# A change to a kernel

A Trainium2 kernel in raw Bass. Each change is traced through the code before it is run; then its result is given, and at the end why.

## The inputs

The reference program's inputs, by name, type and shape:

~~~text
r_dense_features: float32 [512, 128]
ids: int32 [512, 26]
tbl_0: float32 [1250, 128]
tbl_1: float32 [1000, 128]
tbl_2: float32 [1250, 128]
tbl_3: float32 [1250, 128]
tbl_4: float32 [12500, 128]
tbl_5: float32 [1250, 128]
tbl_6: float32 [125000, 128]
tbl_7: float32 [1000, 128]
tbl_8: float32 [12500, 128]
tbl_9: float32 [1250, 128]
tbl_10: float32 [1250, 128]
tbl_11: float32 [1250, 128]
tbl_12: float32 [12500, 128]
tbl_13: float32 [1000, 128]
tbl_14: float32 [12500, 128]
tbl_15: float32 [12500, 128]
tbl_16: float32 [1000, 128]
tbl_17: float32 [12500, 128]
tbl_18: float32 [1250, 128]
tbl_19: float32 [1000, 128]
tbl_20: float32 [1250, 128]
tbl_21: float32 [1000, 128]
tbl_22: float32 [12500, 128]
tbl_23: float32 [1000, 128]
tbl_24: float32 [1250, 128]
tbl_25: float32 [1000, 128]
W_top1: float32 [607, 512]
b_top1: float32 [512]
W_top2: float32 [512, 256]
b_top2: float32 [256]
W_top3: float32 [256, 1]
~~~

## The kernel

This version passes the check below.

~~~python
from contextlib import ExitStack
import numpy as np
import concourse.bass as bass
from concourse import mybir
F32 = mybir.dt.float32
F32R = mybir.dt.float32r
I32 = mybir.dt.int32
ALU = mybir.AluOpType
ACT = mybir.ActivationFunctionType
TABLES = 26
FEATURES = TABLES + 1
SLOTS = 32
COLUMNS = 14
PAIR_PARTS = 4
HOT = (0, 2, 3, 1, 7, 13, 16, 19, 21, 23, 25)
HOT_PARTS = (10, 10, 10, 8, 8, 8, 8, 8, 8, 8, 8)
STEPS = ((0, 8, 2), (0, 0, 8), (1, 8, 2), (1, 0, 8), (2, 8, 2), (2, 0, 8)) + tuple((n, 0, 8) for n in range(3, len(HOT)))
STEP_PARTS = 8
GATHERED = tuple(i for i in range(TABLES) if i not in HOT)
UNIT, BLOCK = 32, 64
TOGETHER = 4
GROUPS = len(GATHERED) // TOGETHER
SINGLE = len(GATHERED) % TOGETHER
UNITS_PER_TILE = 4
PASSES = 1 + UNITS_PER_TILE
GATHERS = PASSES * GROUPS
TURN_EARLY = {5 + p: p for p in range(9)}
EARLY = len(TURN_EARLY)
WARM = (4, 4, 4, 2)
FEATURE_OF = (0, *(1 + i for i in HOT), *(1 + i for i in GATHERED))
def pair_places():
    for k in range(4):
        for g in range(SLOTS):
            for i in range(PAIR_PARTS):
                c = 4 * i + k
                if g >= FEATURES or c >= COLUMNS:
                    yield 32 * k + g, i, None, False
                elif c + 1 <= g <= c + 13:
                    yield 32 * k + g, i, (c, g), False
                elif c + COLUMNS < FEATURES and g != c + COLUMNS:
                    yield 32 * k + g, i, (min(g, c + COLUMNS), max(g, c + COLUMNS)), True
                else:
                    yield 32 * k + g, i, None, False
FREE_ROWS = ((27, 5, 0, 4), (59, 5, 0, 4), (91, 5, 0, 3), (123, 3, 0, 3), (64, 64, 3, 1))
def dense_places():
    return [(p, i) for row, rows, part, parts in FREE_ROWS for p in range(row, row + rows) for i in range(part, part + parts)]
def pieces():
    whole = [(n * BLOCK, BLOCK) for n in range(7)]
    return whole + [(7 * BLOCK, UNIT), (7 * BLOCK + UNIT, UNIT)]
PIECES = pieces()
def pieces_through(sample):
    return sum(first + count <= sample for first, count in PIECES)
def pass_of(u):
    return PASSES * (u // UNITS_PER_TILE) + 1 + u % UNITS_PER_TILE
def dlrm_program(nc, ids, gathered_tables, hot_ids, hot_tables, dense_t, w_pairs, w_again, w2, columns, last_rows, late_rows, y):
    dim, batch = dense_t.shape
    P = 128
    tiles, units, blocks = batch // P, batch // UNIT, batch // BLOCK
    tile_blocks, quads = P // BLOCK, BLOCK // 4
    hidden1, hidden2 = w_pairs.shape[2], w2.shape[1]
    n1, n2 = hidden1 // P, hidden2 // P
    n_hot = len(HOT)
    table_ring, ids_ring, rows_ring = 5, 5, 9
    passes = tiles * PASSES
    n_steps = len(STEPS)
    hot_list = [(n, c) for n, (of, first, count) in enumerate(STEPS) for c in range(count)]
    act_share = [i for i, (n, c) in enumerate(hot_list) if c == 5]
    assert GROUPS == SINGLE == 3 and hidden1 == 512 and 1 + n_hot + len(GATHERED) == FEATURES
    with ExitStack() as ctx:
        def sbuf(name, shape, dt=F32):
            return ctx.enter_context(nc.sbuf_tensor(name, shape, dt))
        def psum(name, shape):
            return ctx.enter_context(nc.psum_tensor(name, shape, F32))
        def sem(name):
            return ctx.enter_context(nc.semaphore(name))
        ids_sb = sbuf("ids_sb", [P, tiles + 1, GATHERS], I32)
        row_at = sbuf("row_at", [P, tiles, GATHERS], I32)
        rows = sbuf("rows", [P, rows_ring, GROUPS, dim])
        dense_sb = sbuf("dense_sb", [P, batch])
        features_t = sbuf("features_t", [P, batch, SLOTS])
        pairs = sbuf("pairs", [P, 2, 2, PAIR_PARTS, P])
        late_sb = sbuf("late_sb", [P, PAIR_PARTS], I32)
        w_pairs_sb = sbuf("w_pairs_sb", [P, PAIR_PARTS, hidden1])
        w_again_sb = sbuf("w_again_sb", [P, PAIR_PARTS, hidden1])
        w2_sb = sbuf("w2_sb", [P, n1, hidden2])
        b1_sb = sbuf("b1_sb", [P, n1])
        last_rows_sb = sbuf("last_rows_sb", [P, 2, hidden2])
        hidden1_t = sbuf("hidden1_t", [P, n1, P])
        biased2 = sbuf("biased2", [P, hidden2])
        weighed2 = sbuf("weighed2", [P, 2, hidden2])
        ones = sbuf("ones", [1, P])
        y_columns = sbuf("y_columns", [P, tiles])
        y_rows = sbuf("y_rows", [tiles, P])
        ident = sbuf("ident", [P, P])
        row_ids = sbuf("row_ids", [P, 2, max(HOT_PARTS)])
        hot_ids_sb = sbuf("hot_ids_sb", [P, ids_ring, batch], I32)
        table_sb = sbuf("table_sb", [P, table_ring, STEP_PARTS * dim])
        table_hi = sbuf("table_hi", [P, 3, STEP_PARTS * dim], F32R)
        table_lo = sbuf("table_lo", [P, 3, STEP_PARTS * dim], F32R)
        distance = sbuf("distance", [P, 2, batch])
        one_hot = sbuf("one_hot", [P, 2, STEP_PARTS, batch], F32R)
        turn_ps = psum("turn_ps", [P, 2, 512])
        gram_ps = psum("gram_ps", [P, 2, quads, 2 * SLOTS])
        layer1_ps = psum("layer1_ps", [P, 512])
        layer2_ps = psum("layer2_ps", [P, 512])
        ids_in, dense_in, rows_found = sem("ids_in"), sem("dense_in"), sem("rows_found")
        hot_ids_in = [sem(f"hot_ids_in{n}") for n in range(n_hot)]
        hot_in = [sem(f"hot_in{n}") for n in range(n_steps)]
        weights_in, pair_weights_in = sem("weights_in"), sem("pair_weights_in")
        w_summed, start_zeroed = sem("w_summed"), sem("start_zeroed")
        ones_made = sem("ones_made")
        ident_zeroed, ident_made, row_ids_made = sem("ident_zeroed"), sem("ident_made"), sem("row_ids_made")
        hi_made, hi_banked, lo_made, distance_made = sem("hi_made"), sem("hi_banked"), sem("lo_made"), sem("distance_made")
        one_hot_dve, one_hot_act = sem("one_hot_dve"), sem("one_hot_act")
        step_used, hot_placed = sem("step_used"), sem("hot_placed")
        dense_joined = [sem(f"dense_joined{t}") for t in range(tiles)]
        rows_in = [sem(f"rows_in{p}") for p in range(passes)]
        first_ids_in = sem("first_ids_in")
        last_rows_in = sem("last_rows_in")
        turned, placed = sem("turned"), sem("placed")
        dense_placed = sem("dense_placed")
        gram_done, pairs_act, pairs_dve, folded = sem("gram_done"), sem("pairs_act"), sem("pairs_dve"), sem("folded")
        layer1_done, layer1_out = sem("layer1_done"), sem("layer1_out")
        layer2_done, layer2_biased = sem("layer2_done"), sem("layer2_biased")
        y_out, y_turned, y_copied, y_stored = sem("y_out"), sem("y_turned"), sem("y_copied"), sem("y_stored")
        n_pair_loads, n_other_loads = 2, 4
        first_gathered = 1 + n_hot
        flat_features = features_t[:, :, :].rearrange("p b s -> p (b s)")
        def samples_of(p):
            t, h = p // PASSES, p % PASSES - 1
            return (t * P, P) if h < 0 else (t * P + h * UNIT, UNIT)
        def pass_columns(p):
            first, size = samples_of(p)
            slots_of = slice(first_gathered, first_gathered + SINGLE) if size == P else slice(first_gathered + SINGLE, FEATURES)
            return features_t[:, first:first + size, slots_of]
        def turned_pass(p):
            first, size = samples_of(p)
            return turn_ps[:, p % 2, 0:P * GROUPS].rearrange("p (b s) -> p b s", b=size)
        last_turned = turn_ps[:, passes % 2, 0:UNIT * TOGETHER].rearrange("p (b s) -> p b s", s=TOGETHER)
        def pair_block(n, j, k):
            count = len(range(k, COLUMNS, 4))
            first, size = PIECES[n]
            b, nq = first % P + j, size // 4
            at = 2 * COLUMNS * (j % 2)
            src = gram_ps[32 * j:32 * j + FEATURES, n % 2, 0:nq, at:at + 2 * COLUMNS].rearrange("p q (h c) -> p q h c", h=2)
            src = src[:, :, :, k:k + 4 * (count - 1) + 1:4].rearrange("p q h i -> p h i q")
            return pairs[32 * k:32 * k + FEATURES, first // P % 2, :, 0:count, b:b + 4 * (nq - 1) + 1:4], src
        def quadrants_of_act(n):
            return (0,) if n == 7 else (0, 1)
        def hot_bank(n):
            return gram_ps[:, (n + n_hot) % 2, 0:quads // 2, :].rearrange("p q c -> p (q c)")
        banks = [layer1_ps[:, :], layer2_ps[:, :], gram_ps[:, 0, quads // 2:, :].rearrange("p q c -> p (q c)")]
        banked = [(n, c, min(count - c, 4)) for n, (of, first, count) in enumerate(STEPS) for c in range(0, count, 4)]
        def banked_before(n):
            return len([at for at in banked if at[0] < n])
        def columns_of(c, count):
            return slice(c * dim, (c + count) * dim)
        def row_id(n, c):
            of, first, count = STEPS[n]
            return row_ids[:, int(HOT_PARTS[of] != STEP_PARTS), first + c:first + c + 1]
        def last_of_table(n):
            return n + 1 == n_steps or STEPS[n + 1][0] != STEPS[n][0]
        def steps_through(table):
            return len([at for at in STEPS if at[0] <= table])
        def one_hot_at(i):
            n, c = hot_list[i]
            return one_hot[:, n % 2, c, :]
        def parts_made(n, of_act):
            return len([i for i, (m, c) in enumerate(hot_list) if m < n and (i in act_share) == of_act])
        layer1_at = [layer1_ps[:, m * P:(m + 1) * P] for m in range(n1)]
        layer2_at = [layer2_ps[:, h * hidden2:(h + 1) * hidden2] for h in range(2)]
        spare = gram_ps[:, 1, quads // 2:quads // 2 + 2, :].rearrange("p q c -> p (q c)")
        last_layer1_at = [layer1_ps[:, 0:P], turn_ps[:, 0, 0:P], turn_ps[:, 1, 0:P], spare]
        y_rows_at = layer1_ps[0:tiles, P:2 * P]
        def table_of(n):
            of, first, count = STEPS[n]
            at = (sum(HOT_PARTS[:of]) + first) * dim
            return hot_tables[:, at:at + count * dim]
        with nc.Block() as block:
            @block.sync
            def _(sp):
                sp.dma_start(ids_sb[:, 0:2, :], ids[:, 0:2, :]).then_inc(first_ids_in, 16)
                for n, (of, first, count) in enumerate(STEPS):
                    if n == 2:
                        sp.wait_ge(hot_in[0], 16)
                    if of != STEPS[n - 1][0] or n == 0:
                        if of >= ids_ring:
                            sp.wait_ge(one_hot_dve, parts_made(steps_through(of - ids_ring), False))
                            sp.wait_ge(one_hot_act, parts_made(steps_through(of - ids_ring), True))
                        sp.dma_start(hot_ids_sb[:, of % ids_ring, :], hot_ids[of:of + 1, :].broadcast_to([P, batch])).then_inc(hot_ids_in[of], 16)
                    if n >= table_ring:
                        sp.wait_ge(lo_made, banked_before(n - table_ring + 1))
                    if n >= 2:
                        sp.dma_start(table_sb[:, n % table_ring, 0:count * dim], table_of(n)).then_inc(hot_in[n], 16)
                    if n == 3:
                        sp.dma_start(ids_sb[:, 2:, :], ids[:, 2:, :]).then_inc(ids_in, 16)
                sp.dma_start(dense_sb[:, :], dense_t).then_inc(dense_in, 16)
                sp.dma_start(w_pairs_sb[:, :, :], w_pairs).then_inc(pair_weights_in, 16)
                sp.dma_start(w_again_sb[:, :, :], w_again).then_inc(pair_weights_in, 16)
                sp.dma_start(w2_sb[:, :, :], w2.rearrange("(c p) n -> p c n", p=P)).then_inc(weights_in, 16)
                sp.dma_start(last_rows_sb[:, :, :], last_rows.broadcast_to([P, 2, hidden2])).then_inc(weights_in, 16)
                sp.dma_start(b1_sb[:, :], columns).then_inc(weights_in, 16)
                sp.dma_start(late_sb[:, :], late_rows).then_inc(weights_in, 16)
                def join_dense(t):
                    at = 0
                    for row, rows, part, parts in FREE_ROWS:
                        sp.dma_start(pairs[row:row + rows, t % 2, 0, part:part + parts, :],
                                     dense_t[at:at + rows * parts, t * P:(t + 1) * P].rearrange("(r i) b -> r i b", i=parts)
                                     ).then_inc(dense_joined[t], 16)
                        at += rows * parts
                sp.wait_ge(start_zeroed, 4)
                join_dense(0)
                join_dense(1)
                for t in range(tiles - 2):
                    sp.wait_ge(layer1_done, (t + 1) * n1)
                    join_dense(t + 2)
                sp.wait_ge(y_copied, 1)
                sp.dma_start(y.rearrange("(t p) o -> t (p o)", p=P), y_rows[:, :]).then_inc(y_stored, 16)
                sp.wait_ge(y_stored, 16)
            @block.gpsimd
            def _(pool):
                nc.gpsimd.memset(ident[:, :], 0.0).then_inc(ident_zeroed, 1)
                for kind, parts in enumerate((STEP_PARTS, max(HOT_PARTS))):
                    nc.gpsimd.iota(row_ids[:, kind, 0:parts], pattern=[[1, parts]], base=0, channel_multiplier=parts,
                                   allow_small_or_imprecise_dtypes=True).then_inc(row_ids_made, 1)
                pool.wait_ge(ident_zeroed, 1)
                nc.gpsimd.affine_select(out=ident[:, :], in_=ident[:, :], compare_op=ALU.not_equal, fill=1.0,
                                        base=0, pattern=[[-1, P]], channel_multiplier=1).then_inc(ident_made, 1)
                for t in range(tiles):
                    pool.wait_ge(rows_found, 1 + min(t, 1))
                    for h in range(PASSES):
                        p = PASSES * t + h
                        if rows_ring <= p < rows_ring + EARLY:
                            pool.wait_ge(step_used, [n for n, early in TURN_EARLY.items() if early == p - rows_ring][0] + 1)
                        elif p >= rows_ring + EARLY:
                            pool.wait_ge(turned, p - rows_ring - EARLY + 1)
                        for m in range(GROUPS):
                            at = h * GROUPS + m
                            pool.indirect_dma_start(rows[:, p % rows_ring, m, :], None, gathered_tables,
                                                    bass.IndirectOffsetOnAxis(ap=row_at[:, t, at:at + 1], axis=0)
                                                    ).then_inc(last_rows_in if t == tiles - 1 and at == GATHERS - 1
                                                               else rows_in[p], 16)
            @block.scalar
            def _(act):
                act.dma_start(table_sb[:, 0, 0:STEPS[0][2] * dim], table_of(0)).then_inc(hot_in[0], 16)
                act.dma_start(table_sb[:, 1, :], table_of(1)).then_inc(hot_in[1], 16)
                def place_pass(p):
                    if p >= EARLY:
                        act.wait_ge(turned, p - EARLY + 1)
                    else:
                        act.wait_ge(step_used, [n for n, early in TURN_EARLY.items() if early == p][0] + 1)
                    act.copy(pass_columns(p), turned_pass(p)).then_inc(placed, 1)
                def place_last_pass():
                    p, most = passes - 1, TOGETHER * (GROUPS - 1)
                    act.wait_ge(turned, p - EARLY + 1)
                    act.copy(pass_columns(p)[:, :, 0:most], turned_pass(p)[:, :, 0:most]).then_inc(placed, 1)
                    act.wait_ge(turned, p - EARLY + 2)
                    act.copy(pass_columns(p)[:, :, most:], last_turned).then_inc(placed, 1)
                def act_part(n):
                    at = [hot_list[i][0] for i in act_share].index(n)
                    return at, act_share[at]
                def distance_part(n):
                    of = STEPS[n][0]
                    at, i = act_part(n)
                    act.wait_ge(hot_ids_in[of], 16)
                    if at >= 2:
                        act.wait_ge(one_hot_act, at - 1)
                    nc.scalar.activation(distance[:, at % 2, :], hot_ids_sb[:, of % ids_ring, :], ACT.Abs, scale=-1.0,
                                         bias=row_id(*hot_list[i])).then_inc(distance_made, 1)
                def one_hot_part(n):
                    at, i = act_part(n)
                    if n >= 2:
                        act.wait_ge(step_used, n - 1)
                    act.wait_ge(distance_made, at + 1)
                    nc.scalar.activation(one_hot_at(i), distance[:, at % 2, :], ACT.Relu, scale=-1.0,
                                         bias=1.0).then_inc(one_hot_act, 1)
                def high_part(n):
                    act.wait_ge(hot_in[n], 16)
                    if n >= 3:
                        act.wait_ge(step_used, n - 2)
                    own = columns_of(0, STEPS[n][2])
                    nc.scalar.activation(table_hi[:, n % 3, own], table_sb[:, n % table_ring, own], ACT.Copy).then_inc(hi_made, 1)
                def bank_high(n):
                    for at, (step, c, count) in enumerate(banked):
                        if step == n:
                            if at >= 3:
                                act.wait_ge(lo_made, at - 2)
                            act.wait_ge(hi_made, n + 1)
                            nc.scalar.activation(banks[at % 3][:, 0:count * dim], table_hi[:, n % 3, columns_of(c, count)].bitcast(F32),
                                                 ACT.Copy).then_inc(hi_banked, 1)
                def copy_whole(n):
                    of = STEPS[n][0]
                    act.wait_ge(step_used, n + 1)
                    for first, end in ((0, BLOCK), (BLOCK, batch)) if of == n_hot - 1 else ((0, batch),):
                        act.copy(features_t[:, first:end, 1 + of], hot_bank(of)[:, first:end]).then_inc(hot_placed, 1)
                high_part(0)
                bank_high(0)
                high_part(1)
                bank_high(1)
                act.wait_ge(row_ids_made, 2)
                distance_part(1)
                one_hot_part(1)
                high_part(2)
                bank_high(2)
                high_part(3)
                bank_high(3)
                for n in range(2, n_steps):
                    if STEPS[n][2] == STEP_PARTS:
                        one_hot_part(n)
                    if last_of_table(n - 1):
                        copy_whole(n - 1)
                    if n + 2 < n_steps:
                        high_part(n + 2)
                    if n + 1 < n_steps and STEPS[n + 1][2] == STEP_PARTS:
                        distance_part(n + 1)
                    if n + 2 < n_steps:
                        bank_high(n + 2)
                    if n - 1 in TURN_EARLY:
                        place_pass(TURN_EARLY[n - 1])
                copy_whole(n_steps - 1)
                place_pass(TURN_EARLY[n_steps - 1])
                place_pass(pass_of(7))
                def pairs_of_act(n, quadrants=(0, 1)):
                    act.wait_ge(gram_done, n + 1)
                    for j in quadrants:
                        for k in range(4):
                            last = act.copy(*pair_block(n, j, k))
                    if j == quadrants_of_act(n)[-1]:
                        last.then_inc(pairs_act, 1)
                def layer1_relu(t, at):
                    if t >= 1:
                        act.wait_ge(layer2_done, t)
                    for m in range(n1):
                        if t < tiles - 1:
                            act.wait_ge(layer1_done, (t + 1) * n1)
                        else:
                            act.wait_ge(layer1_done, t * n1 + m + 1)
                        nc.scalar.activation(hidden1_t[:, m, :], at[m], ACT.Relu, bias=b1_sb[:, m:m + 1]).then_inc(layer1_out, 1)
                act.wait_ge(weights_in, 16 * n_other_loads)
                pairs_of_act(0)
                pairs_of_act(1)
                place_pass(PASSES * 2)
                place_pass(pass_of(8))
                pairs_of_act(2)
                place_pass(pass_of(9))
                layer1_relu(0, layer1_at)
                pairs_of_act(3)
                place_pass(pass_of(10))
                pairs_of_act(4)
                place_pass(pass_of(11))
                layer1_relu(1, layer1_at)
                place_pass(PASSES * 3)
                pairs_of_act(5, (0,))
                place_pass(pass_of(12))
                place_pass(pass_of(13))
                pairs_of_act(5, (1,))
                pairs_of_act(6, (0,))
                place_pass(pass_of(14))
                pairs_of_act(6, (1,))
                pairs_of_act(7, (0,))
                place_last_pass()
                layer1_relu(2, layer1_at)
                pairs_of_act(8)
                layer1_relu(tiles - 1, last_layer1_at)
                act.wait_ge(y_turned, 1)
                act.copy(y_rows[:, :], y_rows_at).then_inc(y_copied, 1)
            @block.vector
            def _(dve):
                nc.vector.memset(features_t[:, 0:batch // 2, FEATURES:SLOTS], 0.0).then_inc(start_zeroed, 1)
                dve.wait_ge(first_ids_in, 16)
                nc.vector.tensor_tensor(row_at[:, 0, :], ids_sb[:, 1, :], ids_sb[:, 0, :], ALU.add).then_inc(rows_found, 1)
                nc.vector.memset(features_t[:, batch // 2:, FEATURES:SLOTS], 0.0).then_inc(start_zeroed, 1)
                dve.wait_ge(row_ids_made, 2)
                def find_other_rows():
                    dve.wait_ge(ids_in, 16)
                    starts = ids_sb[:, 0:1, :].broadcast_to([P, tiles - 1, GATHERS])
                    nc.vector.tensor_tensor(row_at[:, 1:, :], ids_sb[:, 2:, :], starts, ALU.add).then_inc(rows_found, 1)
                def low_pieces(n, pieces):
                    for at in [at for at, (step, c, count) in enumerate(banked) if step == n][pieces]:
                        step, c, count = banked[at]
                        own = columns_of(c, count)
                        dve.wait_ge(hi_banked, at + 1)
                        nc.vector.tensor_tensor(table_lo[:, n % 3, own], table_sb[:, n % table_ring, own],
                                                banks[at % 3][:, 0:count * dim], ALU.subtract).then_inc(lo_made, 1)
                first_piece, second_piece = slice(0, 1), slice(1, None)
                for i, (n, c) in enumerate(hot_list):
                    of = STEPS[n][0]
                    if c == 0:
                        dve.wait_ge(hot_ids_in[of], 16)
                        if n >= 2:
                            dve.wait_ge(step_used, n - 1)
                    if i not in act_share:
                        nc.vector.tensor_scalar(one_hot_at(i), hot_ids_sb[:, of % ids_ring, :], row_id(n, c),
                                                None, ALU.is_equal).then_inc(one_hot_dve, 1)
                    if n == 0 and c == 1:
                        low_pieces(0, first_piece)
                    if n == 1 and c == 2:
                        low_pieces(1, first_piece)
                    if n == 1 and c == 4:
                        low_pieces(1, second_piece)
                    if n == 3 and c == 0:
                        find_other_rows()
                    if n == n_steps - 1 and c in (1, 4):
                        nc.vector.memset(pairs[:, c // 4, :, :, :], 0.0).then_inc(start_zeroed, 1)
                    if n + 1 < n_steps and n > 0:
                        if c == (7 if n == 1 else min(2, STEPS[n][2] - 1)):
                            low_pieces(n + 1, first_piece)
                        if c == (7 if n == 1 else min(6, STEPS[n][2] - 1)):
                            low_pieces(n + 1, second_piece)
                dve.wait_ge(dense_in, 16)
                nc.vector.tensor_copy(features_t[:, :, 0], dense_sb[:, :]).then_inc(dense_placed, 1)
                dve.wait_ge(pair_weights_in, 16 * n_pair_loads)
                for n in range(PAIR_PARTS):
                    nc.vector.tensor_tensor(w_pairs_sb[:, n, :], w_pairs_sb[:, n, :], w_again_sb[:, n, :], ALU.add).then_inc(w_summed, 1)
                def pairs_of_dve(n):
                    dve.wait_ge(gram_done, n + 1)
                    for j in [j for j in range(4) if j not in quadrants_of_act(n)]:
                        for k in range(4):
                            last = nc.vector.tensor_copy(*pair_block(n, j, k))
                    last.then_inc(pairs_dve, 1)
                def fold(n):
                    dve.wait_ge(pairs_act, n + 1)
                    dve.wait_ge(pairs_dve, n + 1)
                    first, size = PIECES[n]
                    dve.wait_ge(dense_joined[first // P], 16 * len(FREE_ROWS))
                    b = first % P
                    both = pairs[:, first // P % 2, :, :, b:b + size]
                    late = late_sb[:, :].rearrange("p (i o) -> p i o", o=1).broadcast_to([P, PAIR_PARTS, size])
                    nc.vector.copy_predicated(both[:, 0], late, both[:, 1]).then_inc(folded, 1)
                def score(t):
                    dve.wait_ge(layer2_done, t + 1)
                    biased = layer2_at[t % 2]
                    if t < tiles - 1:
                        nc.vector.tensor_tensor(biased2[:, :], layer2_at[t % 2], last_rows_sb[:, 0, :], ALU.add).then_inc(layer2_biased, 1)
                        dve.wait_ge(layer2_biased, t + 1)
                        biased = biased2[:, :]
                    nc.vector.scalar_tensor_tensor(weighed2[:, t % 2, :], biased, 0.0, last_rows_sb[:, 1, :], ALU.max, ALU.mult,
                                                   accum_out=y_columns[:, t:t + 1]).then_inc(y_out, 1)
                nc.vector.memset(ones[:, :], 1.0).then_inc(ones_made, 1)
                dve.wait_ge(weights_in, 16 * n_other_loads)
                pairs_of_dve(0)
                pairs_of_dve(1)
                fold(0)
                fold(1)
                pairs_of_dve(2)
                fold(2)
                pairs_of_dve(3)
                fold(3)
                score(0)
                pairs_of_dve(4)
                fold(4)
                pairs_of_dve(5)
                fold(5)
                score(1)
                pairs_of_dve(6)
                pairs_of_dve(7)
                fold(6)
                fold(7)
                pairs_of_dve(8)
                fold(8)
                score(2)
                score(3)
            @block.tensor
            def _(pe):
                def turn_pass(p):
                    if p >= 2:
                        pe.wait_ge(placed, p - 1)
                    pe.wait_ge(rows_in[p], 16 * GROUPS)
                    wide = P // samples_of(p)[1]
                    for m in range(GROUPS):
                        out = turned_pass(p)[:, :, m * wide:(m + 1) * wide].rearrange("p b s -> p s b")
                        last = nc.tensor.transpose(out, rows[:, p % rows_ring, m, :], ident[:, :])
                    if p >= EARLY:
                        last.then_inc(turned, 1)
                def turn_last_pass():
                    p = passes - 1
                    pe.wait_ge(placed, p - 1)
                    pe.wait_ge(rows_in[p], 16 * (GROUPS - 1))
                    for m in range(GROUPS - 1):
                        out = turned_pass(p)[:, :, m * TOGETHER:(m + 1) * TOGETHER].rearrange("p b s -> p s b")
                        last = nc.tensor.transpose(out, rows[:, p % rows_ring, m, :], ident[:, :])
                    last.then_inc(turned, 1)
                    pe.wait_ge(placed, p)
                    pe.wait_ge(last_rows_in, 16)
                    nc.tensor.transpose(last_turned.rearrange("p b s -> p s b"), rows[:, p % rows_ring, GROUPS - 1, :], ident[:, :]).then_inc(turned, 1)
                def products(n):
                    first, size = PIECES[n]
                    if n < 2:
                        pe.wait_ge(dense_placed, 1)
                        pe.wait_ge(hot_placed, n_hot + n)
                    pe.wait_ge(placed, pass_of((first + size) // UNIT - 1) + 1 + (first + size == batch))
                    if n >= 2:
                        pe.wait_ge(pairs_act, n - 1)
                        pe.wait_ge(pairs_dve, n - 1)
                    for q in range(size // 4):
                        for h in range(2):
                            b = first + q * 4 + 2 * h
                            last = nc.tensor.matmul(gram_ps[64 * h:64 * h + SLOTS + FEATURES, n % 2, q, 0:4 * COLUMNS],
                                                    flat_features[:, b * SLOTS:b * SLOTS + SLOTS + FEATURES],
                                                    features_t[:, b:b + 2, 0:2 * COLUMNS], start=True, stop=True)
                    last.then_inc(gram_done, 1)
                def layer1_pairs(t, m, at):
                    pe.wait_ge(folded, pieces_through((t + 1) * P))
                    for i in range(PAIR_PARTS):
                        last = nc.tensor.matmul(at[m], w_pairs_sb[:, i, m * P:(m + 1) * P], pairs[:, t % 2, 0, i, :],
                                                start=(i == 0), stop=(i == PAIR_PARTS - 1))
                    last.then_inc(layer1_done, 1)
                def layer1(t, parts):
                    if t >= 1:
                        pe.wait_ge(layer1_out, t * n1)
                    for m in parts:
                        layer1_pairs(t, m, layer1_at)
                def layer2(t):
                    if t >= 1:
                        pe.wait_ge(layer2_biased, t)
                    for i in range(n1):
                        if t == tiles - 1:
                            pe.wait_ge(layer1_out, t * n1 + i + 1)
                        elif i == 0:
                            pe.wait_ge(layer1_out, (t + 1) * n1)
                        last = nc.tensor.matmul(layer2_at[t % 2], hidden1_t[:, i, :], w2_sb[:, i, :],
                                                start=(i == 0 and t < tiles - 1), stop=(i == n1 - 1))
                    last.then_inc(layer2_done, 1)
                def last_bias():
                    pe.wait_ge(layer2_biased, tiles - 1)
                    pe.wait_ge(weights_in, 16 * n_other_loads)
                    pe.wait_ge(ones_made, 1)
                    nc.tensor.matmul(layer2_at[(tiles - 1) % 2], ones[:, :], last_rows_sb[0:1, 0, :], start=True, stop=False)
                pe.wait_ge(ident_made, 1)
                for copies in WARM:
                    idents = ident[:, :].rearrange("p (o c) -> p o c", o=1).broadcast_to([P, copies, P])
                    nc.tensor.matmul(turn_ps[:, 1, 0:copies * P], ident[:, :], idents, start=True, stop=True)
                for i, (n, c) in enumerate(hot_list):
                    of, first, count = STEPS[n]
                    if c == STEP_PARTS - 2 and n in TURN_EARLY:
                        turn_pass(TURN_EARLY[n])
                    if c == 0 and of >= 2:
                        pe.wait_ge(hot_placed, of - 1)
                    if c == 0:
                        pe.wait_ge(hi_made, n + 1)
                    if c % 4 == 0:
                        pe.wait_ge(lo_made, banked.index((n, c, min(count - c, 4))) + 1)
                    if i in act_share:
                        pe.wait_ge(one_hot_act, act_share.index(i) + 1)
                    else:
                        pe.wait_ge(one_hot_dve, i + 1 - len([a for a in act_share if a < i]))
                    own = columns_of(c, 1)
                    begins, ends = n == 0 or of != STEPS[n - 1][0], last_of_table(n)
                    nc.tensor.matmul(hot_bank(of), table_hi[:, n % 3, own], one_hot_at(i),
                                     start=(begins and c == 0), stop=False)
                    last = nc.tensor.matmul(hot_bank(of), table_lo[:, n % 3, own], one_hot_at(i),
                                            start=False, stop=(ends and c == count - 1))
                    if c == count - 1:
                        last.then_inc(step_used, 1)
                turn_pass(pass_of(7))
                products(0)
                products(1)
                turn_pass(PASSES * 2)
                turn_pass(pass_of(8))
                products(2)
                turn_pass(pass_of(9))
                pe.wait_ge(w_summed, PAIR_PARTS)
                layer1(0, (0, 1, 2, 3))
                products(3)
                turn_pass(pass_of(10))
                layer2(0)
                products(4)
                layer1(1, (0, 1))
                turn_pass(pass_of(11))
                layer1(1, (2, 3))
                turn_pass(PASSES * 3)
                products(5)
                turn_pass(pass_of(12))
                layer2(1)
                turn_pass(pass_of(13))
                products(6)
                turn_pass(pass_of(14))
                layer1(2, (0,))
                products(7)
                layer1(2, (1, 2))
                turn_last_pass()
                layer1(2, (3,))
                products(8)
                layer2(2)
                for m in range(n1):
                    layer1_pairs(tiles - 1, m, last_layer1_at)
                last_bias()
                layer2(tiles - 1)
                pe.wait_ge(y_out, tiles)
                nc.tensor.transpose(y_rows_at, y_columns[:, :], ident[:, :]).then_inc(y_turned, 1)
def kernel(**inputs):
    import numpy as _np
    import concourse.bacc as _bacc
    from concourse import mybir as _mybir
    from concourse.bass_utils import run_bass_kernel_spmd as _run
    nc = _bacc.Bacc("TRN2", target_bir_lowering=False, num_devices=1)
    arrays = {}
    def give(name, a):
        a = _np.ascontiguousarray(a)
        arrays[f"in_{name}"] = a
        return nc.dram_tensor(f"in_{name}", a.shape, _mybir.dt.from_np(a.dtype), kind="ExternalInput").ap()
    w1 = _np.asarray(inputs["W_top1"])
    dim = inputs["r_dense_features"].shape[1]
    pair_row = {}
    for a in range(FEATURES):
        for b in range(a + 1, FEATURES):
            pair_row[a, b] = dim + len(pair_row)
    w_pairs = _np.zeros((128, PAIR_PARTS, w1.shape[1]), w1.dtype)
    late_rows = _np.zeros((128, PAIR_PARTS), _np.int32)
    for p, i, pair, late in pair_places():
        late_rows[p, i] = late
        if pair is not None:
            w_pairs[p, i] = w1[pair_row[tuple(sorted(FEATURE_OF[s] for s in pair))]]
    w_again = _np.zeros_like(w_pairs)
    for d, (p, i) in enumerate(dense_places()):
        w_pairs[p, i] = w1[d]
        w_again[p, i] = w1[dim + len(pair_row) + d]
    columns = _np.asarray(inputs["b_top1"]).reshape(-1, 128).T
    last_rows = _np.stack([_np.asarray(inputs[n]).reshape(-1) for n in ("b_top2", "W_top3")])[None]
    tables = [_np.asarray(inputs[f"tbl_{i}"]) for i in range(TABLES)]
    ids = _np.asarray(inputs["ids"])
    single = ids[:, list(GATHERED[:SINGLE])].reshape(-1, 128, SINGLE).transpose(1, 0, 2)
    by_unit = ids[:, list(GATHERED[SINGLE:])].reshape(-1, UNITS_PER_TILE, UNIT, GROUPS, TOGETHER)
    by_unit = by_unit.transpose(4, 2, 0, 1, 3).reshape(128, -1, UNITS_PER_TILE * GROUPS)
    starts = _np.cumsum([0] + [tables[i].shape[0] for i in GATHERED])[:-1].astype(_np.int32)
    single_starts = _np.tile(starts[None, :SINGLE], (128, 1))
    unit_starts = _np.tile(_np.repeat(starts[SINGLE:].reshape(GROUPS, TOGETHER).T, UNIT, axis=0), UNITS_PER_TILE)
    table_starts = _np.concatenate([single_starts, unit_starts], axis=1).astype(_np.int32)
    hot_tables = []
    for i, parts in zip(HOT, HOT_PARTS):
        padded = _np.zeros((128 * parts, dim), w1.dtype)
        padded[:tables[i].shape[0]] = tables[i]
        hot_tables.append(padded.reshape(128, parts * dim))
    args = [
        give("ids", _np.concatenate([table_starts[:, None], _np.concatenate([single, by_unit], axis=2)], axis=1)),
        give("gathered_tables", _np.concatenate([tables[i] for i in GATHERED])),
        give("hot_ids", ids.T[list(HOT)]),
        give("hot_tables", _np.concatenate(hot_tables, axis=1)),
        give("dense_t", _np.asarray(inputs["r_dense_features"]).T),
        give("w_pairs", w_pairs),
        give("w_again", w_again),
        give("w2", inputs["W_top2"]),
        give("columns", columns),
        give("last_rows", last_rows),
        give("late_rows", late_rows),
    ]
    y = nc.dram_tensor("y", (inputs["ids"].shape[0], 1), _mybir.dt.float32, kind="ExternalOutput").ap()
    dlrm_program(nc, *args, y)
    r = _run(nc, [arrays], core_ids=[0])
    return r.results[0]["y"]
~~~

## The check

Each version is built for the chip and then run in the instruction-level simulator with its race detector on. The run must end, and the outputs must be finite and agree with the reference within bounds. A version can fail by a data race, a semaphore race, a deadlock, NaN or inf, wrong values, a read of memory that it has not written, or a refusal by the build. The simulator fills memory that was never written with NaN and refuses most reads of bytes that still belong to an earlier tile.

## Change 1, to the kernel above

~~~diff
--- before.py
+++ after.py
@@ -12,9 +12,9 @@
 SLOTS = 32
 COLUMNS = 14
 PAIR_PARTS = 4
-HOT = (0, 2, 3, 1, 7, 13, 16, 19, 21, 23, 25)
-HOT_PARTS = (10, 10, 10, 8, 8, 8, 8, 8, 8, 8, 8)
-STEPS = ((0, 8, 2), (0, 0, 8), (1, 8, 2), (1, 0, 8), (2, 8, 2), (2, 0, 8)) + tuple((n, 0, 8) for n in range(3, len(HOT)))
+HOT = (0, 2, 3, 5, 1, 7, 13, 16, 19, 21, 23, 25)
+HOT_PARTS = (10, 10, 10, 10, 8, 8, 8, 8, 8, 8, 8, 8)
+STEPS = tuple(step for n, parts in enumerate(HOT_PARTS) for step in ((n, 8, 2), (n, 0, 8)) if parts == 10 or step[1] == 0)
 STEP_PARTS = 8
 GATHERED = tuple(i for i in range(TABLES) if i not in HOT)
 UNIT, BLOCK = 32, 64
@@ -23,8 +23,8 @@
 SINGLE = len(GATHERED) % TOGETHER
 UNITS_PER_TILE = 4
 PASSES = 1 + UNITS_PER_TILE
-GATHERS = PASSES * GROUPS
-TURN_EARLY = {5 + p: p for p in range(9)}
+GATHERS = SINGLE + UNITS_PER_TILE * GROUPS
+TURN_EARLY = {5 + p: p for p in range(11)}
 EARLY = len(TURN_EARLY)
 WARM = (4, 4, 4, 2)
 FEATURE_OF = (0, *(1 + i for i in HOT), *(1 + i for i in GATHERED))
@@ -65,7 +65,7 @@
     n_steps = len(STEPS)
     hot_list = [(n, c) for n, (of, first, count) in enumerate(STEPS) for c in range(count)]
     act_share = [i for i, (n, c) in enumerate(hot_list) if c == 5]
-    assert GROUPS == SINGLE == 3 and hidden1 == 512 and 1 + n_hot + len(GATHERED) == FEATURES
+    assert GROUPS == 3 and SINGLE > 0 and hidden1 == 512 and 1 + n_hot + len(GATHERED) == FEATURES
     with ExitStack() as ctx:
         def sbuf(name, shape, dt=F32):
             return ctx.enter_context(nc.sbuf_tensor(name, shape, dt))
@@ -133,9 +133,11 @@
             first, size = samples_of(p)
             slots_of = slice(first_gathered, first_gathered + SINGLE) if size == P else slice(first_gathered + SINGLE, FEATURES)
             return features_t[:, first:first + size, slots_of]
+        def gathers_of(p):
+            return SINGLE if samples_of(p)[1] == P else GROUPS
         def turned_pass(p):
             first, size = samples_of(p)
-            return turn_ps[:, p % 2, 0:P * GROUPS].rearrange("p (b s) -> p b s", b=size)
+            return turn_ps[:, p % 2, 0:P * gathers_of(p)].rearrange("p (b s) -> p b s", b=size)
         last_turned = turn_ps[:, passes % 2, 0:UNIT * TOGETHER].rearrange("p (b s) -> p b s", s=TOGETHER)
         def pair_block(n, j, k):
             count = len(range(k, COLUMNS, 4))
@@ -234,8 +236,8 @@
                             pool.wait_ge(step_used, [n for n, early in TURN_EARLY.items() if early == p - rows_ring][0] + 1)
                         elif p >= rows_ring + EARLY:
                             pool.wait_ge(turned, p - rows_ring - EARLY + 1)
-                        for m in range(GROUPS):
-                            at = h * GROUPS + m
+                        for m in range(gathers_of(p)):
+                            at = m if h == 0 else SINGLE + (h - 1) * GROUPS + m
                             pool.indirect_dma_start(rows[:, p % rows_ring, m, :], None, gathered_tables,
                                                     bass.IndirectOffsetOnAxis(ap=row_at[:, t, at:at + 1], axis=0)
                                                     ).then_inc(last_rows_in if t == tiles - 1 and at == GATHERS - 1
@@ -319,7 +321,6 @@
                         place_pass(TURN_EARLY[n - 1])
                 copy_whole(n_steps - 1)
                 place_pass(TURN_EARLY[n_steps - 1])
-                place_pass(pass_of(7))
                 def pairs_of_act(n, quadrants=(0, 1)):
                     act.wait_ge(gram_done, n + 1)
                     for j in quadrants:
@@ -339,7 +340,6 @@
                 act.wait_ge(weights_in, 16 * n_other_loads)
                 pairs_of_act(0)
                 pairs_of_act(1)
-                place_pass(PASSES * 2)
                 place_pass(pass_of(8))
                 pairs_of_act(2)
                 place_pass(pass_of(9))
@@ -465,9 +465,9 @@
                 def turn_pass(p):
                     if p >= 2:
                         pe.wait_ge(placed, p - 1)
-                    pe.wait_ge(rows_in[p], 16 * GROUPS)
+                    pe.wait_ge(rows_in[p], 16 * gathers_of(p))
                     wide = P // samples_of(p)[1]
-                    for m in range(GROUPS):
+                    for m in range(gathers_of(p)):
                         out = turned_pass(p)[:, :, m * wide:(m + 1) * wide].rearrange("p b s -> p s b")
                         last = nc.tensor.transpose(out, rows[:, p % rows_ring, m, :], ident[:, :])
                     if p >= EARLY:
@@ -552,10 +552,8 @@
                                             start=False, stop=(ends and c == count - 1))
                     if c == count - 1:
                         last.then_inc(step_used, 1)
-                turn_pass(pass_of(7))
                 products(0)
                 products(1)
-                turn_pass(PASSES * 2)
                 turn_pass(pass_of(8))
                 products(2)
                 turn_pass(pass_of(9))
~~~

### Trace

1. The hunks, in order.
- Constants: `HOT` gains table 5, `HOT_PARTS` gains a 10, and `STEPS` is generated.
- `GATHERS` becomes `SINGLE + UNITS_PER_TILE * GROUPS`; `TURN_EARLY` covers 11 passes.
- The assert is relaxed to `GROUPS == 3 and SINGLE > 0`.
- New `gathers_of(p)`; `turned_pass` width follows it (`turn_ps`).
- Pool gather loop: count and `at` index into `row_at`, `rows`, `rows_in`.
- ACT: `place_pass(pass_of(7))` and `place_pass(PASSES * 2)` removed (`placed`).
- PE `turn_pass`: wait threshold and transpose count.
- PE: `turn_pass(pass_of(7))` and `turn_pass(PASSES * 2)` removed.

2. Shapes. `HOT` has 12 entries and `GATHERED` has 14, so GROUPS = 3, SINGLE = 2, and 1 + 12 + 14 = 27 = FEATURES. Four batch tiles give 20 passes. GATHERS = 2 + 12 = 14. The host concatenates `single` (2 wide) with `by_unit` (12 wide), which is 14, and `table_starts` is 2 + 12 as well. Both operands of the add into `row_at` are 14 wide. This closes. Table 5 has 1250 rows, so it fits in 1280 rows.

3. Gather index. For h = 0, `at` is 0, 1. For h = 1 it is 2 + 0 + m = 2..4. For h = 4 it is 2 + 9 + m = 11..13. The last, 13, equals GATHERS - 1, so on tile 3 only that gather increments `last_rows_in`. `rows_in[19]` then reaches 32, and `turn_last_pass` waits `16 * (GROUPS - 1)` = 32. Full passes make two gathers, reach 32, and wait 16 * 2. Closed by `gathers_of(p)` appearing at both ends.

4. Steps generated. Tables 0..3 have ten parts: steps 0 (0,8,2), 1 (0,0,8), 2 (1,8,2), 3 (1,0,8), 4 (2,8,2), 5 (2,0,8), 6 (3,8,2), 7 (3,0,8). Tables 4..11 are steps 8..15 with eight parts. n_steps = 16. Step 6 now has count 2, where every step from 5 on had count 8 before.

5. PSUM banks. `hot_bank(of)` uses (of + 12) % 2, so table 11 uses half 1 and table 10 half 0. `products(0)` waits `hot_placed` 12: eleven copies of tables 0..10 plus the first part of table 11. `products(1)` waits 13, the last part. Half 1 is therefore rewritten only after table 11 has been copied. `banks[2]` is in half 0, and its final DVE read is covered by the `lo_made` waits before the last hot matmuls. This closes.

6. Step 6 in the low-part pipeline. On DVE at n = 6, both `min(2, STEPS[n][2] - 1)` and `min(6, STEPS[n][2] - 1)` are 1, so both pieces of step 7 are made at c = 1, as at steps 2 and 4. At n = 5, the second slice of step 6's single piece is empty. ACT skips `one_hot_part(6)` because its count is 2, and distance for step 7 is made in iteration 6. `act_share` has entries only for eight-part steps. PE at step 6 waits `hot_placed` 2; table 1 is copied in ACT iteration 4. No cycle appears.

7. Which step turns which pass? `TURN_EARLY` is {5:0, 6:1, 7:2, ..., 15:10}. The PE issues a turn under `if c == STEP_PARTS - 2 and n in TURN_EARLY`, which means c == 6. At step 5, c reaches 6 and `turn_pass(0)` runs. At step 6, c takes only 0 and 1, so `turn_pass(1)` is not issued. At step 7 c reaches 6 and `turn_pass(2)` runs. Is pass 1 turned elsewhere? The later explicit calls are passes 11, 12, 13, 14, 15, 16, 17, 18 and the last, 19. Pass 1 is turned nowhere.

8. Consequence on ACT. Iteration 7 has n - 1 = 6 in `TURN_EARLY`, so `place_pass(1)` runs. Its wait is `step_used` 7, which step 6's last matmul supplies regardless. It copies `turn_ps[:, 1, 0:384]` to samples 0..31, slots 15..26. Who wrote that bank? The `WARM` matmuls wrote `turn_ps[:, 1, 0:512]` with identity products. The bytes are finite, written and ordered, so there is neither NaN nor an unwritten read. Twelve gathered features of 32 samples are identity columns instead of embeddings, and `products(0)` consumes them: wrong values on every schedule.

9. Does the missing turn stall anything? `placed` still rises once per place. `turn_pass(2)` waits 1, `turn_pass(3)` waits 2, and `turn_pass(10)` waits 9, supplied by passes 0..8. Pass 10 is placed after `copy_whole(15)`. `turned` counts from pass 11: pass 11 waits 1, and the last waits 9 and 10. Neither list of later calls leaves a gap. No deadlock.

10. Consequence on `rows`. `pe.wait_ge(rows_in[p], 16 * gathers_of(p))` was the only wait on each `rows_in`. For p = 1 it is not issued, so `rows_in[1]` is waited by nobody. Pool gather pass 10 writes `rows[:, 10 % 9 = 1, m, :]` for m = 0, 1, the same bytes as pass 1's first two gathers. Before it Pool waits `step_used` for early 1, which is step 6 + 1 = 7. That value follows `turn_pass(0)` and its `rows_in[0]` wait only. It says nothing about pass 1's DMAs.

11. Could the common Pool queue order them? The Trainium skill's DMA page states that two DMAs through the same engine are not ordered, that a later one may finish its write before an earlier one, and that the completion semaphore is the order available. Both gathers are issued from Pool with no completion wait between them. The two writes of slot 1 are an unordered write-write pair: a data race, whatever the real times are.

12. Other reuses of the ring. Pass 9 (slot 0) waits `step_used` 6, after `turn_pass(0)` in step 5. Pass 11 (slot 2) waits 8, after pass 2's turn in step 7. Pass 19 (slot 1) waits 16, after pass 10's turn in step 15, which waited `rows_in[10]`. These close; only pass 1 to pass 10 is open.

13. Weighing. One cause, the two-part step 6 mapped to a turn that needs c == 6, gives two faults. The unordered rewrite of `rows` slot 1 occurs in mid-run, when pass 10 is gathered. The wrong values are certain too but show only when the outputs are compared at the end. A race detector that follows semaphore order should stop the run first. If it takes one queue's DMA writes as ordered, the failure is wrong values instead. The forecast is the data race.

Verdict before the run: it fails with a data race (chance of passing: 2 in 100).

### Result

The version failed with a data race.

~~~text
RaceCondition: Single-core race (core 0)
WRITE(rows) without proper synchronization with prior op WRITE(rows) that updates rows_in1 to 16, but this WRITE only waited on rows_in1 >= 0. Both are SDMA packets (numbered per (queue, engine) ring, over the whole run, in the order their producers registered them): prior is packets on SWDGE queue 0 (qPoolDynamic) engines 0,1,2,3,4,5,6,7,8,9,10,11,12,13,14,15 (#2 on engine 0); current is packets on SWDGE queue 0 (qPoolDynamic) engines 0,1,2,3,4,5,6,7,8,9,10,11,12,13,14,15 (#28 on engine 0): same ring (engine 0), but no packet from #2 up to (not including) #28 carries DMB or WB, and a bit on t [cut]
Prior Instruction I-157 :  PL DMACopy out=[dt.float32@rows_set+384:[[3456, 128], [1, 128]]] in=[dt.float32@in_gathered_tables_set:[[128, 220000], [1, 128]], dt.int32@row_at_set+2:[[56, 128], [1, 1]], R[Pool_last_index_155]] queue=qPoolDynamic mode=Copy oob_is_err=True cce_op=AluOpType.bypass single_packet=False ant_dge_precooked=False  update:S[rows_in1]+=16
Current Instruction I-239 :  PL DMACopy out=[dt.float32@rows_set+384:[[3456, 128], [1, 128]]] in=[dt.float32@in_gathered_tables_set:[[128, 220000], [1, 128]], dt.int32@row_at_set+28:[[56, 128], [1, 1]], R[Pool_last_index_237]] queue=qPoolDynamic mode=Copy oob_is_err=True cce_op=AluOpType.bypass single_packet=False ant_dge_precooked=False  update:S[rows_in10]+=16
~~~

## Trying a fix

Steps 7, 10 and 11 found this: the prior write I-157 (`rows_in1`) is pass 1's first gather, the current I-239 (`rows_in10`) pass 10's, both in `rows` slot 1. Two-part step 6 never reaches `c == STEP_PARTS - 2`; the turn must follow `count`. The message is cut.

~~~diff
--- before.py
+++ after.py
@@ -533,5 +533,5 @@
                 for i, (n, c) in enumerate(hot_list):
                     of, first, count = STEPS[n]
-                    if c == STEP_PARTS - 2 and n in TURN_EARLY:
+                    if c == count - 2 and n in TURN_EARLY:
                         turn_pass(TURN_EARLY[n])
                     if c == 0 and of >= 2:
~~~

Step 6 now issues `turn_pass(1)` at `c == 0`, so `rows_in[1]` is waited before step 6 raises `step_used` to 7, the value pass 10's gather and `place_pass(1)` wait for. Eight-part steps still turn at `c == 6`. Pass 1's gathers need only `rows_found` 1, so the earlier wait closes no cycle. Slot 1 and the placed features are both cured. The remaining risk is a fault in the rest of change 1 that the race hid. Chance of passing: 93 in 100.

The patched version passed the check.

The run confirms that `count - 2` lets step 6 issue `turn_pass(1)` without a new race, deadlock or wrong value; the patched version was not run on a chip. The patch cures the fault and gives up no part of the change. "must follow `count`" is too strong: keying `TURN_EARLY` to steps that reach `c == 6`, with a turn and place added for any pass left over, would mend it too.

## Why change 1 failed

The deciding rule, in both the message and the Trainium skill's DMA page, is that one queue does not order two DMA writes; a wait for the completion count does. Before the change every step from 5 on had eight parts, so each early pass was turned, and its `rows_in` wait came before the `step_used` count that releases its ring slot. A chip is harmed in any case: by the code, `place_pass(1)` copies the `WARM` result instead of embeddings.

The trace in hindsight. The forecast was right. Step 7 decided it, and steps 10 and 11 reached the reported pair. Step 10's "was the only wait on each `rows_in`" fails for pass 19, which `turn_last_pass` awaits at 32; for pass 1 it holds. The result settles step 13's doubt whether one queue's writes count as ordered. Step 8's wrong values were not reached in the failing run; the patched version turns pass 1 in step 6 and lacks them.

To carry over. When a schedule table keyed by step number is reused after step lengths change, check that each key's step reaches the loop index that triggers the work. For any consumer skipped, list the semaphore wait that goes with it and every later ring reuse that relied on it.
